# A change to a kernel

A Trainium2 kernel in raw Bass. Each change is traced through the code before it is run; then its result is given, and at the end why.

## The inputs

The reference program's inputs, by name, type and shape:

~~~text
x: float32 [4, 1024, 256]
ctx_1024: float32 [4, 77, 256]
mask_BxS2_bk0: bool [4, 77]
L0_attn_Wq: float32 [128, 256]
L0_attn_bq: float32 [128]
L0_attn_Wk: float32 [128, 256]
L0_attn_bk: float32 [128]
L0_attn_Wv: float32 [128, 256]
L0_attn_bv: float32 [128]
L0_attn_Wo: float32 [256, 128]
L0_attn_bo: float32 [256]
L0_xattn_w_q: float32 [256, 256]
L0_xattn_b_q: float32 [256]
L0_xattn_w_kv: float32 [256, 512]
L0_xattn_b_kv: float32 [512]
L0_xattn_w_out: float32 [256, 256]
L0_xattn_b_out: float32 [256]
L0_ffn_ln_g: float32 [256]
L0_ffn_ln_b: float32 [256]
L0_ffn_w1: float32 [1024, 256]
L0_ffn_w2: float32 [256, 1024]
L1_attn_Wq: float32 [256, 256]
L1_attn_bq: float32 [256]
L1_attn_Wk: float32 [256, 256]
L1_attn_bk: float32 [256]
L1_attn_Wv: float32 [256, 256]
L1_attn_bv: float32 [256]
L1_attn_Wo: float32 [256, 256]
L1_attn_bo: float32 [256]
L1_attn_conv_w: float32 [16, 16, 3]
L1_attn_conv_b: float32 [16]
L1_xattn_ln_x_g: float32 [256]
L1_xattn_ln_x_b: float32 [256]
L1_xattn_ln_l_g: float32 [256]
L1_xattn_ln_l_b: float32 [256]
L1_xattn_q_gamma: float32 [64]
L1_xattn_k_gamma: float32 [64]
L1_xattn_W_q: float32 [256, 256]
L1_xattn_W_kv: float32 [256, 512]
L1_xattn_W_out: float32 [256, 256]
L1_xattn_b_out: float32 [256]
L1_ffn_gate_w: float32 [8, 256]
L1_ffn_w_gate: float32 [8, 256, 352]
L1_ffn_w_up: float32 [8, 256, 352]
L1_ffn_w_down: float32 [8, 352, 256]
L1_ffn_sw_gate: float32 [256, 704]
L1_ffn_sw_up: float32 [256, 704]
L1_ffn_sw_down: float32 [704, 256]
~~~

## The kernel

This version passes the check below. Parts that the changes do not touch are left out, as marked.

~~~python
import math
from contextlib import ExitStack
import concourse.bass as bass
from concourse import mybir
F32 = mybir.dt.float32
F32R = mybir.dt.float32r
BF16 = mybir.dt.bfloat16
F16 = mybir.dt.float16
I32 = mybir.dt.int32
U32 = mybir.dt.uint32
ALU = mybir.AluOpType
ACT = mybir.ActivationFunctionType
AXIS = mybir.AxisListType
P = 128
B = 4
S = 1024
D = 256
DC = D // P
TB = S // P
# ... lines 20 to 24 left out
BANK = 512
class Count:
    def __init__(self, sem):
        self.sem = sem
        self.base = PRIME
    def at(self, n):
        return self.base + n
# ... lines 32 to 72 left out
class Norm:
    def __init__(self, core, sb):
        self.core = core
# ... lines 76 to 82 left out
        self.xT = sb("ln_xT", [P, DC, S], F32)
# ... lines 84 to 104 left out
    core = n.core
# ... lines 106 to 109 left out
    core = n.core
# ... lines 111 to 115 left out
    core = n.core
# ... lines 117 to 126 left out
    core = n.core
# ... lines 128 to 149 left out
    core = n.core
# ... lines 151 to 158 left out
def norm_scalar(a, n, b, gain=None, shift=None, bank0=4):
    core = n.core
    for u in range(2):
        for c in range(DC):
            bank = (bank0 + 2 * u + c) * BANK
            a.wait_ge(n.turned.sem, n.turned.at(4 * b + 2 * u + c + 1))
            dst = n.xT[:, c, u * HALF:(u + 1) * HALF]
            if gain is None:
                a.activation(dst, core.PS[:, bank:bank + HALF], ACT.Copy).then_inc(n.xT_ready.sem, 1)
# ... lines 168 to 203 left out
def stage_causal_attention(core, w):
    nc, PS, X = core.nc, core.PS, core.X
# ... lines 206 to 209 left out
    v_summed = c("v_summed")
# ... lines 211 to 221 left out
    mixed = c("mixed")
    mixT_ready = c("mixT_ready")
    projected = c("projected")
    inverted = c("inverted")
    added = c("added")
    residual = c("residual")
    with ExitStack() as ctx:
# ... lines 229 to 231 left out
        wq, wk, wv = (sb(k, [P, DC, P], F32) for k in ("wq", "wk", "wv"))
# ... lines 233 to 236 left out
        V = sb("V", [P, TB, P], F32)
# ... lines 238 to 251 left out
        with nc.Block() as block:
            @block.sync
            def _(sp):
                for dst, src in ((wq[:], chunked(w["Wq"])), (wk[:], chunked(w["Wk"])), (wv[:], chunked(w["Wv"])),
# ... lines 256 to 266 left out
            def _(t):
                with t.Fori(0, B) as b:
# ... lines 269 to 272 left out
                    for k, weight in enumerate((wq, wk)):
                        for half in range(2):
                            bank = (2 * k + half) * BANK
                            for ch in range(DC):
                                last = t.matmul(PS[:, bank:bank + HALF], weight[:, ch, :],
                                                n.xT[:, ch, half * HALF:(half + 1) * HALF],
                                                start=ch == 0, stop=ch == DC - 1)
                            last.then_inc(qk_summed.sem, 1)
                    for tile in range(TB):
                        col = 4 * BANK + tile * P
                        for ch in range(DC):
                            last = t.matmul(PS[:, col:col + P], n.xT[:, ch, tile * P:(tile + 1) * P], wv[:, ch, :],
                                            start=ch == 0, stop=ch == DC - 1)
                        if tile % 4 == 3:
                            last.then_inc(v_summed.sem, 1)
# ... lines 288 to 312 left out
                    def mix(j):
# ... lines 314 to 316 left out
                        t.wait_ge(mixT_ready.sem, mixT_ready.at(TB * b + j))
                        for k in range(j + 1):
                            last = t.matmul(mix_at(j), V[:, k, :], probsT[j % 2][:, k, :], start=k == 0, stop=k == j)
                        last.then_inc(mixed.sem, 1)
                    def project(j):
                        t.wait_ge(mixT_ready.sem, mixT_ready.at(TB * b + j + 1))
                        t.wait_ge(added.sem, added.at(TB * b + j))
# ... lines 324 to 334 left out
            def _(a):
                with a.Fori(0, B) as b:
                    a.wait_ge(v_summed.sem, v_summed.at(2 * b))
# ... lines 338 to 353 left out
                    for j in range(TB + 2):
                        if 0 <= j - 1 < TB:
# ... lines 356 to 358 left out
                            a.activation(probsT[(j - 1) % 2][:, 0:k, :].rearrange("p k q -> p (k q)"),
                                         turned_at(0, k), ACT.Copy).then_inc(probsT_lo.sem, 1)
                        if j < TB:
                            exps(j)
                        if 0 <= j - 2 < TB:
                            a.wait_ge(mixed.sem, mixed.at(TB * b + j - 1))
                            a.wait_ge(projected.sem, projected.at(TB * b + j - 3))
                            a.activation(mixT[j % 2][:], mix_at(j - 2), ACT.Copy).then_inc(mixT_ready.sem, 1)
            @block.vector
            def _(v):
                norm_vector(v, n, 0)
                v.wait_ge(loaded.sem, loaded.at(16 * LOADS))
                with v.Fori(0, B) as b:
# ... lines 372 to 378 left out
                    for half in range(2):
                        bank = (4 + half) * BANK
                        v.wait_ge(v_summed.sem, v_summed.at(2 * b + 1 + half))
                        v.tensor_tensor(V[:, 4 * half:4 * half + 4, :],
                                        PS[:, bank:bank + HALF].rearrange("p (t d) -> p t d", t=4),
                                        bv[:].unsqueeze(1).to_broadcast([P, 4, P]), ALU.add).then_inc(v_ready.sem, 1)
                    for j in range(TB + 3):
# ... lines 386 to 399 left out
                        if 0 <= j - 3 < TB:
# ... lines 401 to 405 left out
                            v.scalar_tensor_tensor(X[:, TB * b + i, :], out_at(i), inv_sum[:, i:i + 1],
                                                   X[:, TB * b + i, :], ALU.mult, ALU.add).then_inc(added.sem, 1)
                            v.wait_ge(added.sem, added.at(TB * b + i + 1))
# ... lines 409 to 413 left out
    for k in (v_summed, q_ready, k_ready, v_ready):
# ... lines 415 to 417 left out
    for k in (scored, masked, max_ready, probs_ready, turned_lo, probsT_lo, mixed, mixT_ready, projected, inverted,
              added, residual):
        k.passed(TB * B)
def stage_context_attention(core, w):
    nc, PS, X = core.nc, core.PS, core.X
    c = core.count
    H, HD = 16, 16
    HC = H // DC
    U = DC * TB
    ALL = U * B
    TILES = TB * B
    PARTS = 3
    WIDTH = PARTS * HD + 1
# ... lines 431 to 440 left out
    v_left = c("v_left")
# ... lines 442 to 453 left out
    mixed = c("mixed")
# ... lines 455 to 458 left out
    mixT_ready = c("mixT_ready")
    projected = c("projected")
    added = c("added")
    with ExitStack() as ctx:
# ... lines 463 to 473 left out
        V = sb("V", [Z, B, H, WIDTH], BF16)
# ... lines 475 to 498 left out
        with nc.Block() as block:
# ... lines 500 to 547 left out
            def _(t):
# ... lines 549 to 555 left out
                def columns(b, k, bank):
                    half, m = k // 2, k % 2
                    t.wait_ge(n.xT_ready.sem, n.xT_ready.at(4 * b + 4))
                    for ch in range(DC):
                        last = t.matmul(bank, wq[:, ch, m * P:(m + 1) * P],
                                        n.xT[:, ch, half * HALF:(half + 1) * HALF], start=ch == 0, stop=ch == DC - 1)
# ... lines 562 to 576 left out
                def mix_values(u):
# ... lines 578 to 583 left out
                    for h in range(HC):
                        for part in range(2):
                            last = t.matmul(mix_at(u)[:, h, :], probsT[u % KEEP][0:Z, part * HC + h, :],
                                            V[:, b, ch * HC + h, :], start=part == 0, stop=part == 1)
                    last.then_inc(mixed.sem, 1)
                def turn_mix(tile):
                    t.wait_ge(normalized.sem, normalized.at(2 * tile + 2))
                    t.wait_ge(mixT_ready.sem, mixT_ready.at(tile))
# ... lines 592 to 595 left out
                def project(tile):
                    t.wait_ge(mixT_ready.sem, mixT_ready.at(tile + 1))
                    t.wait_ge(added.sem, added.at(tile))
# ... lines 599 to 627 left out
                for u in range(ALL + TAIL):
# ... lines 629 to 639 left out
                    if b + 1 < B and (at in NORM_FILL or at in Q_FILL):
                        if u % 2:
                            t.wait_ge(added.sem, added.at((u - 9) // 2 + 1))
                        else:
                            t.wait_ge(mixT_ready.sem, mixT_ready.at((u - 8) // 2 + 1))
# ... lines 645 to 649 left out
            def _(a):
                def move_norm(b, k, bank):
# ... lines 652 to 654 left out
                    a.activation(n.xT[:, ch, half * HALF:(half + 1) * HALF], bank, ACT.Copy).then_inc(n.xT_ready.sem, 1)
# ... lines 656 to 661 left out
                def value_part(i):
                    return V[:, :, :, i * HD:(i + 1) * HD]
                def mixT_copy(tile):
                    a.wait_ge(mix_turned.sem, mix_turned.at(tile + 1))
                    a.wait_ge(projected.sem, projected.at(tile))
                    a.activation(mixT[:].rearrange("p c q -> p (c q)"), mixT_bank, ACT.Copy).then_inc(mixT_ready.sem, 1)
# ... lines 668 to 671 left out
                def high(u):
# ... lines 673 to 675 left out
                    a.activation(halves[u % KEEP][:, 0, :, 0:Z], probs[u % KEEP][:].rearrange("p a h z -> p (a h) z"),
                                 ACT.Copy).then_inc(probs_high.sem, 1)
# ... lines 678 to 681 left out
                a.activation(value_part(0), values[:], ACT.Copy).then_inc(v_split[0].sem, 1)
                for k in range(4):
                    move_queries(0, k, PS[:, k * BANK:(k + 1) * BANK])
                a.wait_ge(v_left.sem, v_left.at(1))
                a.activation(value_part(1), values[:], ACT.Copy).then_inc(v_split[1].sem, 1)
# ... lines 687 to 698 left out
            def _(v):
# ... lines 700 to 710 left out
                v.memset(V[:, :, :, PARTS * HD:WIDTH], 1.0).then_inc(values_ready.sem, 1)
                v.memset(lift[:], LIFT).then_inc(values_ready.sem, 1)
                v.wait_ge(v_split[0].sem, v_split[0].at(1))
                v.tensor_tensor(values[:], values[:], V[:, :, :, 0:HD], ALU.subtract).then_inc(v_left.sem, 1)
# ... lines 715 to 743 left out
                def add(tile):
                    v.wait_ge(biased.sem, biased.at(4 * (tile // TB) + 4))
                    v.wait_ge(projected.sem, projected.at(tile + 1))
                    v.tensor_tensor(X[:, tile, :], out_bank, X[:, tile, :], ALU.add).then_inc(added.sem, 1)
# ... lines 748 to 759 left out
                for u in range(ALL + TAIL):
# ... lines 761 to 763 left out
                    if u == 0:
                        v.wait_ge(v_split[1].sem, v_split[1].at(1))
                        v.tensor_tensor(V[:, :, :, 2 * HD:3 * HD], values[:], V[:, :, :, HD:2 * HD], ALU.subtract)\
# ... lines 767 to 787 left out
    for k in (*v_split, v_left):
# ... lines 789 to 796 left out
    for k in (mix_turned, mixT_ready, projected, added):
# ... lines 798 to 819 left out
        self.core, self.flat, self.ranks = core, A, ranks
# ... lines 821 to 847 left out
    PS, units = q.core.PS, q.units
# ... lines 849 to 872 left out
    PS, units = q.core.PS, q.units
# ... lines 874 to 921 left out
class Search:
    ROUNDS = 31
    WIDE = 16
    LIFT = 2.0 ** 107
    def __init__(self, core, sb, name, largest, ranks, result, scratch):
        self.core, self.ranks, self.largest = core, ranks, largest
# ... lines 928 to 947 left out
        both = scratch[0][:].bitcast(BF16)
# ... lines 949 to 976 left out
        bank = 0 if r < self.WIDE or r % 2 == 0 else 2
# ... lines 978 to 1120 left out
def quantile_scale(core, tag, A, largest, step, inv_step, signed=None):
    nc, PS = core.nc, core.PS
# ... lines 1123 to 1224 left out
        self.core, self.values, self.up, self.out1 = core, values, up, out1
# ... lines 1226 to 1252 left out
    nc, PS, X = core.nc, core.PS, core.X
# ... lines 1254 to 1583 left out
def stage_conv_attention(core, w):
    nc, PS, X = core.nc, core.PS, core.X
# ... lines 1586 to 1588 left out
    H, HD = 16, 16
    PARTS = 3
    WIDE = 64
    U = TB * H
    ALL = U * B
    PAIRS = U // 2
# ... lines 1595 to 1601 left out
    v_summed = c("v_summed")
# ... lines 1603 to 1608 left out
    v_left = c("v_left")
# ... lines 1610 to 1624 left out
    mixed = c("mixed")
# ... lines 1626 to 1632 left out
    mixT_ready = c("mixT_ready")
    projected = c("projected")
    added = c("added")
    with ExitStack() as ctx:
# ... lines 1637 to 1639 left out
        wq, wk, wv, wo = (sb(k, [P, DC, D], F32) for k in ("wq", "wk", "wv", "wo"))
# ... lines 1641 to 1646 left out
        V = sb("V", [P, TB, H, WIDE], BF16)
# ... lines 1648 to 1669 left out
        def value_part(side, i):
            return V[:, :, side * 8:(side + 1) * 8, i * HD:(i + 1) * HD]
        def value_whole(side):
            return n.xT[:, side, :].rearrange("p (t h e) -> p t h e", t=TB, e=HD)
# ... lines 1674 to 1682 left out
        with nc.Block() as block:
            @block.sync
            def _(sp):
                heads = P // HD
                for dst, src in ((wk[:], chunked(w["Wk"])), (wq[:], chunked(w["Wq"])), (wv[:], chunked(w["Wv"])),
# ... lines 1688 to 1755 left out
            def _(t):
# ... lines 1757 to 1773 left out
                def mix_values(p):
# ... lines 1775 to 1780 left out
                    for k in range(TB):
                        for part in range(2):
                            last = t.matmul(mix_bank[part * WIDE:(part + 1) * WIDE, at:at + 2 * P], V[:, k, h, :],
# ... lines 1784 to 1794 left out
                def turn_mix(b, k):
                    groups = GROUPS * (b + 1) - (1 if k < 2 else 0)
                    t.wait_ge(normalized.sem, normalized.at(groups))
                    if k % 2:
                        t.wait_ge(mixT_ready.sem, mixT_ready.at(4 * b + k))
# ... lines 1800 to 1804 left out
                def project(b, k, groups):
                    t.wait_ge(normalized.sem, normalized.at(groups))
                    t.wait_ge(mixT_ready.sem, mixT_ready.at(4 * b + 4))
                    if k:
                        t.wait_ge(added.sem, added.at(4 * b + k))
# ... lines 1810 to 1821 left out
                def columns(b, k, weight, bank, done):
                    m, half = k // 2, k % 2
                    t.wait_ge(n.xT_ready.sem, n.xT_ready.at(4 * b + 4))
                    for ch in range(DC):
                        last = t.matmul(bank, weight[:, ch, m * P:(m + 1) * P],
                                        n.xT[:, ch, half * HALF:(half + 1) * HALF], start=ch == 0, stop=ch == DC - 1)
                    last.then_inc(done.sem, 1)
                def values(k, bank):
                    for i in range(2):
                        for ch in range(DC):
                            last = t.matmul(bank[:, i * D:(i + 1) * D], n.xT[:, ch, (2 * k + i) * P:(2 * k + i + 1) * P],
                                            wv[:, ch, :], start=ch == 0, stop=ch == DC - 1)
                    last.then_inc(v_summed.sem, 1)
                def bank(i):
                    return PS[:, i * BANK:(i + 1) * BANK]
# ... lines 1837 to 1848 left out
                for u in range(ALL + TAIL):
# ... lines 1850 to 1852 left out
                    if u >= MIX_LAG + 4 and (u - MIX_LAG - 4) % 4 == 0 and (u - MIX_LAG - 4) // 4 < GROUPS * B:
                        if b and at in (5, 9):
                            t.wait_ge(mixT_ready.sem, mixT_ready.at(4 * (b - 1) + (at - 1) // 2))
                        elif b and at in (13, 17):
                            t.wait_ge(added.sem, added.at(4 * (b - 1) + (at - 9) // 2))
                        elif b + 1 < B and at - 1 in NORM_FILL:
                            t.wait_ge(n.xT_ready.sem, n.xT_ready.at(4 * (b + 1) + NORM_FILL[at - 1] + 1))
                        elif b + 1 < B and at - 1 in Q_FILL:
                            t.wait_ge(q_whole.sem, q_whole.at(4 * (b + 1) + Q_FILL[at - 1] + 1))
                        elif b + 1 < B and at - 1 in K_FILL:
                            t.wait_ge(k_ready.sem, k_ready.at(4 * (b + 1) + K_FILL[at - 1] + 1))
                        elif b + 1 < B and at - 1 in V_FILL:
# ... lines 1865 to 1887 left out
            def _(a):
                def tap(hh, ch, k):
# ... lines 1890 to 1896 left out
                    a.activation(tap_of[:, ch, :], K[b % 2][:, ch, k:S + k], ACT.Copy,
                                 scale=taps[:, ch, 3 * h + k:3 * h + k + 1]).then_inc(tapped.sem, 1)
                def high(hh, ch):
                    a.wait_ge(scored.sem, scored.at(TB * (hh - 1)))
                    a.wait_ge(tap_three.sem, tap_three.at(DC * hh + ch + 1))
                    a.activation(KH[hh % 2][:, ch, :], KC[:, ch, :], ACT.Copy).then_inc(key_high.sem, 1)
# ... lines 1903 to 1906 left out
                def high_probs(u):
# ... lines 1908 to 1910 left out
                    a.activation(halves[u % 4][:, 0, :], scores_at(u), ACT.Copy, scale=LIFT)\
                        .then_inc(probs_high.sem, 1)
                def move_mixT(group):
# ... lines 1914 to 1918 left out
                    a.activation(group_mixT[:], mix_bank, ACT.Copy).then_inc(mixT_moved.sem, 1)
                def move_norm(b, k, bank):
# ... lines 1921 to 1924 left out
                    a.activation(n.xT[:, ch, half * HALF:(half + 1) * HALF], bank, ACT.Copy).then_inc(n.xT_ready.sem, 1)
# ... lines 1926 to 1932 left out
                def move_turned(b, k):
                    a.wait_ge(mix_turned.sem, mix_turned.at(4 * b + k + 1))
                    a.activation(K[b % 2][:, :, 1 + 2 * k * P:1 + (2 * k + 2) * P],
                                 back_bank.rearrange("p (c q) -> p c q", c=DC), ACT.Copy).then_inc(mixT_ready.sem, 1)
                def queries(b, j):
# ... lines 1938 to 1941 left out
                    a.activation(QH[:, :, cols], Q[:, :, cols], ACT.Copy).then_inc(q_high.sem, 1)
                def values(b, side, part):
                    if part == 0:
                        a.wait_ge(v_ready.sem, v_ready.at(4 * b + 4))
                        if b:
                            a.wait_ge(mixed.sem, mixed.at(PAIRS * b - (0 if side else PAIRS // 2)))
                    else:
                        a.wait_ge(v_left.sem, v_left.at(2 * b + side + 1))
                    a.activation(value_part(side, part), value_whole(side), ACT.Copy).then_inc(v_split[part].sem, 1)
# ... lines 1951 to 1993 left out
            def _(v):
                norm_vector(v, n, 0)
                for tile in range(TB):
                    v.memset(V[:, tile, :, PARTS * HD:PARTS * HD + 1], 1.0)
                    last = v.memset(V[:, tile, :, PARTS * HD + 1:WIDE], 0.0)
# ... lines 1999 to 2042 left out
                def move_values(b, k, bank):
                    v.wait_ge(v_summed.sem, v_summed.at(4 * b + k + 1))
                    for i in range(2):
                        cols = slice((2 * k + i) * P, (2 * k + i + 1) * P)
                        last = v.tensor_tensor(n.xT[:, :, cols], bank[:, i * D:(i + 1) * D]
# ... lines 2048 to 2050 left out
                def values_left(b, side):
                    v.wait_ge(v_split[0].sem, v_split[0].at(2 * b + side + 1))
                    v.tensor_tensor(value_whole(side), value_whole(side), value_part(side, 0), ALU.subtract)\
                        .then_inc(v_left.sem, 1)
# ... lines 2055 to 2058 left out
                def add(b, k):
# ... lines 2060 to 2062 left out
                    v.tensor_tensor(rows, back_bank.rearrange("p (i d) -> p i d", i=2), rows, ALU.add)\
                        .then_inc(added.sem, 1)
# ... lines 2065 to 2136 left out
    for k in (q_summed, k_summed, v_summed, q_whole, k_ready, v_ready, mix_turned, mixT_ready, projected, added, biased):
# ... lines 2138 to 2146 left out
    for i, k in enumerate(turned):
        k.passed(32 * len(range(i, PAIRS * B, 3)))
    mixed.passed(PAIRS * B)
    for k in (mixT_moved, mix_back, sums_ready, inverted, parts_added, normalized):
        k.passed(GROUPS * B)
    for k in (*v_split, v_left):
# ... lines 2153 to 2155 left out
def stage_latent_attention(core, w):
    nc, PS, X = core.nc, core.PS, core.X
    c = core.count
    H, HD = 4, 64
    U = H * TB
    PAIRS = U // 2
# ... lines 2162 to 2167 left out
    PARTS = 3
# ... lines 2169 to 2175 left out
    raw_ready = c("raw_ready")
# ... lines 2177 to 2184 left out
    v_summed = c("v_summed")
    v_high, v_left, v_middle, v_low = c("v_high"), c("v_left"), c("v_middle"), c("v_low")
# ... lines 2187 to 2194 left out
    mixed = c("mixed")
    inverted = c("inverted")
    mixT_ready = c("mixT_ready")
    projected = c("projected")
    added = c("added")
    with ExitStack() as ctx:
        def sb(name, shape, dt=F32):
            return ctx.enter_context(nc.sbuf_tensor("e_" + name, shape, dt))
        wqk, wv = sb("wqk", [P, DC, 2 * D]), sb("wv", [P, DC, D])
# ... lines 2204 to 2217 left out
        V = sb("V", [P, TB, H, PARTS * HD], BF16)
# ... lines 2219 to 2223 left out
        with ExitStack() as pre:
# ... lines 2225 to 2231 left out
            xT = tmp("xT", [P, DC, B * Z])
            ctx_raw = tmp("raw", [Z, B, H, HD])
            ctx_left = tmp("left", [Z, B, H, HD])
# ... lines 2235 to 2237 left out
            with nc.Block() as block:
                @block.sync
                def _(sp):
                    sp.dma_start(rows[:], w["ctx"].rearrange("b z d -> z b d")).then_inc(rows_in.sem, 16)
                    for dst, src in ((x_gain[:], w["ln_x_g_col"]), (x_shift[:], w["ln_x_b_col"]),
                                     (wqk[:, :, D:2 * D], chunked(w["W_kv"])[:, :, 0:D]),
                                     (wv[:], chunked(w["W_kv"])[:, :, D:2 * D])):
# ... lines 2245 to 2326 left out
                def _(t):
# ... lines 2328 to 2334 left out
                    for b in range(B):
                        bank = PS[0:Z, (2 + b) * BANK:(3 + b) * BANK]
                        for cols, weight in ((slice(0, D), wqk[:, :, D:2 * D]), (slice(D, 2 * D), wv[:])):
                            for ch in range(DC):
                                last = t.matmul(bank[:, cols], xT[:, ch, b * Z:(b + 1) * Z], weight[:, ch, :],
# ... lines 2340 to 2349 left out
                def _(a):
                    a.wait_ge(ctx_loaded.sem, ctx_loaded.at(16 * 4))
                    for ch in range(DC):
                        a.wait_ge(ctx_pe.sem, ctx_pe.at(ch + 1))
                        a.activation(xT[:, ch, :], PS[:, ch * BANK:ch * BANK + B * Z], ACT.Identity,
                                     bias=x_shift[:, ch:ch + 1], scale=x_gain[:, ch:ch + 1]).then_inc(ctx_act.sem, 1)
                    for b in range(B):
                        a.wait_ge(ctx_pe.sem, ctx_pe.at(DC + b + 1))
                        bank = PS[0:Z, (2 + b) * BANK:(3 + b) * BANK]
                        a.activation(ctx_values[:, b, :, 0:HD], bank[:, D:2 * D].rearrange("z (h e) -> z h e", h=H),
                                     ACT.Copy).then_inc(ctx_act.sem, 1)
                    a.wait_ge(ctx_vec.sem, ctx_vec.at(5 * B))
                    a.activation(ctx_values[:, :, :, HD:2 * HD], ctx_left[:], ACT.Copy).then_inc(ctx_act.sem, 1)
                    for b in range(B):
                        a.wait_ge(ctx_pe.sem, ctx_pe.at(DC + B + b + 1))
                        a.activation(ctx_KH[:, b, :, 0:Z],
                                     PS[:, b * BANK:b * BANK + H * Z].rearrange("p (h z) -> p h z", h=H), ACT.Copy,
# ... lines 2367 to 2383 left out
        left = [sb(f"v_left{i}", [P, H, HD]) for i in range(2)]
# ... lines 2385 to 2391 left out
        def bank(i):
            return PS[:, i * BANK:(i + 1) * BANK]
        def turned_qk(j, part):
            return bank(2 + 2 * (j % 2) + part).rearrange("p (h q) -> p h q", h=H)
        def out_at(i):
            return PS[:, 7 * BANK + i * D:7 * BANK + (i + 1) * D]
        def split(u):
# ... lines 2399 to 2405 stand in the diff
                sp.wait_ge(cleared.sem, cleared.at(6))
                for g in range(ALL):
                    p, i = g // 2, g % 2
                    if i == 0 and p >= 2:
                        sp.wait_ge(mixed.sem, mixed.at(p - 1))
                    sp.wait_ge(probs_low.sem, probs_low.at(g + 1))
                    sp.dma_start_transpose(probsT[p % 2][:, :, i, :], halves[g % 3][:].rearrange("p a s -> p (a s)"))\
                        .then_inc(turned[g % 4].sem, 16)
            @block.tensor
            def _(t):
# ... lines 2416 to 2422 left out
                    last.then_inc(n.turned.sem, 1)
                def multiply_qk(b, j):
                    t.wait_ge(n.xT_ready.sem, n.xT_ready.at(4 * b + 4))
                    if j >= 2:
                        t.wait_ge(raw_ready.sem, raw_ready.at(TB * b + j - 1))
                    for ch in range(DC):
                        last = t.matmul(bank(j % 2), n.xT[:, ch, j * P:(j + 1) * P], wqk[:, ch, :], start=ch == 0,
# ... lines 2430 to 2441 stand in the diff
                    t.wait_ge(unit_ready.sem, unit_ready.at(TB * b + j + 1))
                    t.wait_ge(probs_ready.sem, probs_ready.at(U * b))
                    if j >= 2:
                        t.wait_ge(qk_ready.sem, qk_ready.at(2 * (TB * b + j) - 2))
                    for part in range(2):
                        for h in range(H):
                            twice = unit[j % 2][:, part * H + h, :, :].rearrange("p a e -> p (a e)")
                            last = t.transpose(turned_qk(j, part)[:, h, :], twice, core.ident[:])
                    last.then_inc(qk_turned.sem, 1)
                def scores(b, u):
                    j, h = split(u)
# ... lines 2453 to 2459 stand in the diff
                    query = QS[:, h, j * P:(j + 1) * P]
                    for half in range(2):
                        cols = slice(half * HALF, (half + 1) * HALF)
                        t.matmul(scores_at(u)[:, cols], query, KH[:, h, cols], start=True, stop=False)
                        t.matmul(scores_at(u)[:, cols], query, KL[:, h, cols], start=False, stop=True)
                    t.matmul(scores_at(u)[:, S:W], query, ctx_KH[:, b, h, :], start=True, stop=False)
                    t.matmul(scores_at(u)[:, S:W], query, ctx_KL[:, b, h, :], start=False, stop=True)\
                        .then_inc(scored.sem, 1)
                def mix_values(b, p):
                    h, pair = p % H, PAIRS * b + p
# ... lines 2470 to 2473 left out
                    t.wait_ge(mixT_ready.sem, mixT_ready.at(pair))
                    def moving(part, k):
                        return probsT[pair % 2][:, part * KB + k, :, :].rearrange("p i q -> p (i q)")
                    for k in range(TB):
                        for part in range(2):
                            t.matmul(mix_bank, V[:, k, h, 0:2 * HD], moving(part, k), start=k + part == 0, stop=False)
# ... lines 2480 to 2482 left out
                    for k in range(TB):
                        for part in range(2):
                            t.matmul(mix_bank[part * HD:(part + 1) * HD, :], V[:, k, h, 2 * HD:3 * HD],
# ... lines 2486 to 2490 left out
                def project(b, p):
                    pair = PAIRS * b + p
                    t.wait_ge(mixT_ready.sem, mixT_ready.at(pair + 1))
                    t.wait_ge(added.sem, added.at(2 * pair))
# ... lines 2495 to 2497 left out
                def behind(b, u):
                    if u >= 7 and u % 2 and (u - 7) // 2 < PAIRS:
                        project(b, (u - 7) // 2)
                    if u >= 5 and u % 2 and (u - 5) // 2 < PAIRS:
                        mix_values(b, (u - 5) // 2)
                for b in range(B):
                    for s in range(STEPS):
                        if b:
                            behind(b - 1, U + s)
                        if s == 0:
                            for k in range(4):
# ... lines 2509 to 2523 stand in the diff
                for i in range(3):
                    g.memset(halves[i][:, :, W:WP], 0.0).then_inc(cleared.sem, 1)
                def invert(b, j):
                    g.wait_ge(sizes.sem, sizes.at(TB * b + j + 1))
                    g.tensor_scalar(floor[:, j, :], size[:, j, :], 1.0 / HD, RMS_FLOOR, ALU.mult, ALU.max)\
                        .then_inc(floored.sem, 1)
# ... lines 2530 to 2533 left out
                def values_low(b, j):
                    g.wait_ge(v_middle.sem, v_middle.at(TB * b + j + 1))
                    g.tensor_tensor(V[:, j, :, 2 * HD:3 * HD], left[j % 2][:], V[:, j, :, HD:2 * HD], ALU.subtract)\
                        .then_inc(v_low.sem, 1)
# ... lines 2538 to 2564 left out
                        g.tensor_tensor(n.tmp3[:], n.tmp[:], core.minus_half[:, 0:TB], ALU.pow)\
                            .then_inc(n.pow_steps.sem, 1)
                    if step == 6:
                        g.tensor_tensor(n.rstd[:], n.tmp3[:], n.tmp2[:], ALU.mult).then_inc(n.rstd_ready.sem, 1)
                for b in range(B):
                    for s in range(STEPS):
                        if s < TB:
# ... lines 2572 to 2581 stand in the diff
                        if b + 1 < B and 23 <= u < 23 + TB:
                            add_bias(TB * (b + 1) + u - 23)
            @block.scalar
            def _(a):
                def move_norm(b, k):
                    half, ch = k // 2, k % 2
                    a.wait_ge(n.turned.sem, n.turned.at(4 * b + k + 1))
                    a.wait_ge(v_summed.sem, v_summed.at(TB * b))
                    a.activation(n.xT[:, ch, half * HALF:(half + 1) * HALF], bank(k), ACT.Identity,
                                 bias=l_shift[:, ch:ch + 1], scale=l_gain[:, ch:ch + 1]).then_inc(n.xT_ready.sem, 1)
                def move_raw(b, j):
# ... lines 2593 to 2595 left out
                    a.activation(raw[j % 3][:].rearrange("p g e -> p (g e)"), bank(j % 2), ACT.Copy)\
                        .then_inc(raw_ready.sem, 1)
                    a.wait_ge(sizes.sem, sizes.at(TB * b + j))
                    a.wait_ge(raw_ready.sem, raw_ready.at(TB * b + j + 1))
                    a.activation(square[:], raw[j % 3][:], ACT.Square).then_inc(squared.sem, 1)
                def qk_copy(b, j):
                    cols = slice(j * P, (j + 1) * P)
                    a.wait_ge(qk_turned.sem, qk_turned.at(TB * b + j + 1))
                    a.wait_ge(scored.sem, scored.at(U * b))
                    a.activation(QS[:, :, cols], turned_qk(j, 0), ACT.Copy, scale=q_gamma[:, 0:1])\
                        .then_inc(q_high.sem, 1)
# ... lines 2607 to 2615 stand in the diff
                    a.activation(V[:, j, :, HD:2 * HD], left[j % 2][:], ACT.Copy).then_inc(v_middle.sem, 1)
                def copy_mix(pair):
                    a.wait_ge(mixed.sem, mixed.at(pair + 1))
                    a.wait_ge(projected.sem, projected.at(pair - 1))
                    a.activation(mixT[pair % 2][:].rearrange("p i q -> p (i q)"), mix_bank, ACT.Copy)\
                        .then_inc(mixT_ready.sem, 1)
                def exps(g):
# ... lines 2623 to 2628 left out
                def high(g):
# ... lines 2630 to 2632 left out
                    a.activation(halves[g % 3][:, 0, 0:W], probs[g % 3][:], ACT.Copy).then_inc(probs_high.sem, 1)
                def behind(b, u):
                    if u >= 6 and u % 2 == 0 and (u - 6) // 2 < PAIRS:
                        copy_mix(PAIRS * b + (u - 6) // 2)
                for b in range(B):
                    for s in range(STEPS):
                        if b:
                            behind(b - 1, U + s)
                        if s == 0:
                            for k in range(4):
# ... lines 2643 to 2661 stand in the diff
                def normalize_qk(b, j):
                    v.wait_ge(inverse.sem, inverse.at(TB * b + j + 1))
                    v.wait_ge(qk_turned.sem, qk_turned.at(TB * b + j - 1))
                    v.wait_ge(raw_ready.sem, raw_ready.at(TB * b + j + 1))
                    v.tensor_tensor(unit[j % 2][:], raw[j % 3][:].unsqueeze(2).to_broadcast([P, G8, 2, HD]),
                                    inv[:, j, :].unsqueeze(2).unsqueeze(3).to_broadcast([P, G8, 2, HD]), ALU.mult)\
                        .then_inc(unit_ready.sem, 1)
# ... lines 2669 to 2672 left out
                                           QS[HD:P, :, cols].bitcast(F32), ALU.mult, ALU.subtract)\
                        .then_inc(qk_ready.sem, 1)
                    v.wait_ge(k_high.sem, k_high.at(TB * b + j + 1))
                    v.scalar_tensor_tensor(KL[:, :, cols], turned_qk(j, 1), k_gamma[:, 0:1],
                                           KH[:, :, cols].bitcast(F32), ALU.mult, ALU.subtract)\
                        .then_inc(qk_ready.sem, 1)
                def add_squares(b, j):
# ... lines 2680 to 2688 stand in the diff
                    v.wait_ge(scored.sem, scored.at(g + 1))
                    v.tensor_tensor(scores_at(u)[:, S:W], scores_at(u)[:, S:W], lowered[:, b, :], ALU.add)\
                        .then_inc(masked.sem, 1)
                    v.wait_ge(masked.sem, masked.at(g + 1))
                    v.tensor_reduce(own_neg_max[g % 2][:], scores_at(u), AXIS.X, ALU.max, negate=True)\
                        .then_inc(own_max.sem, 1)
                    v.wait_ge(own_max.sem, own_max.at(g + 1))
# ... lines 2696 to 2698 left out
                def invert(pair):
                    v.wait_ge(probs_ready.sem, probs_ready.at(2 * pair + 2))
                    v.wait_ge(added.sem, added.at(2 * pair - 6))
                    v.reciprocal(inv_sum[pair % 4][:], sums[pair % 2][:]).then_inc(inverted.sem, 1)
                def add(pair):
                    b, p = pair // PAIRS, pair % PAIRS
# ... lines 2705 to 2707 left out
                    v.wait_ge(added.sem, added.at(2 * pair))
                    for i in range(2):
                        tile = X[:, TB * b + 2 * (p // H) + i, :]
                        v.scalar_tensor_tensor(tile, out_at(i), inv_sum[pair % 4][:, i:i + 1], tile, ALU.mult,
                                               ALU.add).then_inc(added.sem, 1)
# ... lines 2713 to 2724 left out
                def behind(b, u):
                    if u >= 2 and u % 2 == 0 and (u - 2) // 2 < PAIRS:
                        invert(PAIRS * b + (u - 2) // 2)
                    if u >= 7 and u % 2 and (u - 7) // 2 < PAIRS:
                        add(PAIRS * b + (u - 7) // 2)
                for b in range(B):
                    for s in range(STEPS):
                        if b:
# ... lines 2733 to 2747 stand in the diff
                            stats(b + 1, 2 * u - 15)
                        if b + 1 < B and 11 <= u < 15:
                            aggregate(b + 1, 2 * u - 22)
# ... lines 2751 to 2757 stand in the diff
    qk_ready.passed(2 * TILES)
    for k in (qk_summed, raw_ready, squared, sizes, floored, inverse, unit_ready, qk_turned, q_high, k_high, v_summed,
              v_high, v_left, v_middle, v_low, biased):
        k.passed(TILES)
    for k in (scored, masked, own_max, max_ready, probs_ready, probs_high, probs_low, added):
        k.passed(ALL)
    for k in turned:
        k.passed(16 * ALL // 4)
    for k in (mixed, inverted, mixT_ready, projected):
        k.passed(PAIRS * B)
def stage_expert_ffn(core, w, out):
    nc, PS, X = core.nc, core.PS, core.X
# ... lines 2770 to 2811 left out
    with ExitStack() as ctx:
# ... lines 2813 to 2815 left out
        at = base
# ... lines 2817 to 2849 left out
        xT = [tmp(f"xT{i}", [P, DC, S]) for i in range(2)]
# ... lines 2851 to 2856 left out
        before_f, before = tmp("before_f", [P, P]), tmp("before", [P, P], BF16)
# ... lines 2858 to 2880 left out
        def split_high(a, n):
            gate(core, a, weight_in[n], weight_in[n].at(16))
            a.activation(WH[:, split_order[n], :], raw[split_order[n]][:], ACT.Copy).then_inc(weight_high.sem, 1)
# ... lines 2884 to 2892 left out
        def high_part(a, j):
# ... lines 2894 to 2896 left out
            a.activation(WH[:, net, cols], raw[net][:, cols], ACT.Copy).then_inc(part_high.sem, 1)
# ... lines 2898 to 2924 left out
        CHOSEN, PLACED, STEPS = 12, 27, 38
# ... lines 2926 to 2936 left out
        def y_free(eng, k):
            if k >= B0:
                eng.wait_ge(b_added.sem, b_added.at(k - B0 + 1))
            elif k >= R0:
                eng.wait_ge(y_kept.sem, y_kept.at(k - R0 + 1))
            elif k >= 0:
                eng.wait_ge(a_added.sem, a_added.at(k + 1))
        gathered = [T[6], T[2], T[0], T[1]]
        with nc.Block() as block:
# ... lines 2946 to 3036 left out
            def _(t):
# ... lines 3038 to 3056 left out
                def up(k):
                    if k == 0:
                        t.wait_ge(weight_low.sem, weight_low.at(1))
                    if k == R0:
                        t.wait_ge(part_low.sem, part_low.at(PIECES))
                        t.wait_ge(route.sem, route.at(STEPS))
# ... lines 3063 to 3106 left out
                for b in range(B):
# ... lines 3108 to 3119 left out
                    for j in range(TB):
                        for ch in range(DC):
                            col = 7 * BANK + (TB * b + j) * E
                            last = t.matmul(PS[:, col:col + E], xT[b % 2][:, ch, j * P:(j + 1) * P],
# ... lines 3124 to 3138 left out
            def _(a):
                def high_x(k):
                    a.wait_ge(x_turned.sem, x_turned.at(k + 1))
                    a.wait_ge(upped.sem, upped.at(k - 1))
                    a.activation(xTH[k % 2][:].rearrange("p c q -> p (c q)"), xT_bank, ACT.Copy).then_inc(x_high.sem, 1)
                def keep_y(k):
# ... lines 3145 to 3150 left out
                    a.activation(T[r % 2][:], y_bank(k), ACT.Copy).then_inc(y_kept.sem, 1)
                for b in range(B):
                    for u in range(2):
                        for ch in range(DC):
# ... lines 3155 to 3157 left out
                            a.activation(xT[b % 2][:, ch, u * HALF:(u + 1) * HALF], PS[:, bank:bank + HALF], ACT.Copy)\
# ... lines 3159 to 3161 left out
                for i in range(K + 3):
# ... lines 3163 to 3171 left out
                    if i == 3 * EARLY:
                        a.wait_ge(route.sem, route.at(STEPS))
# ... lines 3174 to 3181 left out
                    if 0 <= i - 1 < K:
                        a.wait_ge(h_turned.sem, h_turned.at(i))
                        a.wait_ge(downed.sem, downed.at(i - 1))
                        a.activation(hTH[:].rearrange("p c q -> p (c q)"), hT_bank, ACT.Copy).then_inc(h_high.sem, 1)
            @block.vector
            def _(v):
# ... lines 3188 to 3216 left out
                def pick_experts():
                    v.wait_ge(const_built.sem, const_built.at(10))
                    v.wait_ge(gated.sem, gated.at(B))
                    left = logits
                    for i in range(2):
                        below = (shifted, lowered)[i]
                        step(v, v.tensor_reduce(top[i][:], left, AXIS.X, ALU.max))
                        step(v, v.tensor_tensor(below[:], left, per_tile(top[i][:]), ALU.subtract))
# ... lines 3225 to 3228 left out
                        if i == 0:
                            step(v, v.scalar_tensor_tensor(masked[:], pick[0][:], NEG, shifted[:], ALU.mult, ALU.add))
                            left = masked[:]
# ... lines 3232 to 3272 left out
                for i in range(K + 3):
# ... lines 3274 to 3285 left out
                    if i == 6:
                        weigh_picks(v)
                        assert k == STEPS, k
# ... lines 3289 to 3301 left out
        core = Core(nc, ctx)
        def sb(name, shape, dt=F32):
            return ctx.enter_context(nc.sbuf_tensor(name, shape, dt))
        core.X = sb("residual_stream", [P, NT, D])
        core.PS = ctx.enter_context(nc.psum_tensor("psum", [P, 8 * BANK], F32))
        core.ident = sb("ident", [P, P])
        core.causal = sb("causal", [P, P])
        core.cross_mask = sb("cross_mask", [P, Z])
        core.head_rows = sb("head_rows", [P, 8])
        core.minus_half = sb("minus_half", [P, 64])
        core.ones = sb("ones", [P, P])
        core.expert_rows = nc.dram_tensor("expert_rows", ((2 * NT + 7) * P, D), F32, kind="Internal").ap()
# ... lines 3314 to 3362 left out
~~~

## The check

Each version is built for the chip and then run in the instruction-level simulator with its race detector on. The run must end, and the outputs must be finite and agree with the reference within bounds. A version can fail by a data race, a semaphore race, a deadlock, NaN or inf, wrong values, a read of memory that it has not written, or a refusal by the build. The simulator fills memory that was never written with NaN and refuses most reads of bytes that still belong to an earlier tile. The race detector takes semaphore waits and drains, with what follows from them, as order. Queue order serves between TensorE's matmuls and transposes, except in the row-tile case below; on another engine it does not order a compute instruction's write after an earlier compute instruction's read, whatever the distance. It also counts as data races, when nothing orders them, two engines on one PSUM bank and 32-partition quadrant, reads included; two matmuls from different row tiles of one tiling mode into one bank and quadrant; and two Pool instructions in which different Q7 cores both read or both write the same 16 partitions, the cores being counted from each operand's start partition. A wait on an engine's compute instruction covers its earlier compute instructions. Most reads of SBUF or PSUM bytes last written under another tensor's name are refused, padding included.

## Change 1, to the kernel above

~~~diff
--- before.py
+++ after.py
@@ -2399,7 +2399,10 @@
             return 2 * (u // (2 * H)) + u % 2, (u // 2) % H
         def unit_turned(g):
             return turned[g % 4].at(16 * (g // 4 + 1))
-        STEPS = TB + 6
+        STEPS = TB + 3
+        def value_at(j):
+            at = (6 + j // 2 % 2) * BANK + j % 2 * D
+            return PS[:, at:at + D]
         with nc.Block() as block:
             @block.sync
             def _(sp):
@@ -2430,12 +2433,13 @@
                                         stop=ch == DC - 1)
                     last.then_inc(qk_summed.sem, 1)
                 def multiply_v(b, j):
-                    if j < 2:
-                        t.wait_ge(raw_ready.sem, raw_ready.at(TB * b + TB))
+                    if j < 4:
+                        t.wait_ge(mixT_ready.sem, mixT_ready.at(PAIRS * b))
+                        t.wait_ge(added.sem, added.at(U * b))
                     else:
-                        t.wait_ge(v_left.sem, v_left.at(TB * b + j - 1))
+                        t.wait_ge(v_left.sem, v_left.at(TB * b + j // 2 * 2 - 2))
                     for ch in range(DC):
-                        last = t.matmul(bank(j % 2)[:, 0:D], n.xT[:, ch, j * P:(j + 1) * P], wv[:, ch, :],
+                        last = t.matmul(value_at(j), n.xT[:, ch, j * P:(j + 1) * P], wv[:, ch, :],
                                         start=ch == 0, stop=ch == DC - 1)
                     last.then_inc(v_summed.sem, 1)
                 def turn_qk(b, j):
@@ -2453,7 +2457,6 @@
                     g = U * b + u
                     if u == 0:
                         t.wait_ge(qk_ready.sem, qk_ready.at(2 * TB * (b + 1)))
-                        t.wait_ge(v_left.sem, v_left.at(TB * (b + 1)))
                         t.wait_ge(cleared.sem, cleared.at(3))
                     if u >= 2:
                         t.wait_ge(probs_ready.sem, probs_ready.at(g - 1))
@@ -2509,15 +2512,15 @@
                                 turn_norm(b, k)
                         if s < TB:
                             multiply_qk(b, s)
-                        elif s < TB + 4:
-                            multiply_v(b, 2 * (s - TB))
-                            multiply_v(b, 2 * (s - TB) + 1)
                         if 0 <= s - 3 < TB:
                             turn_qk(b, s - 3)
                     for u in range(U):
                         scores(b, u)
+                        if u < 4:
+                            multiply_v(b, 2 * u)
+                            multiply_v(b, 2 * u + 1)
                         behind(b, u)
-                for s in range(STEPS):
+                for s in range(6):
                     behind(B - 1, U + s)
             @block.gpsimd
             def _(g):
@@ -2572,10 +2575,10 @@
                             invert(b, s)
                             if b == 0:
                                 add_bias(s)
-                        if TB <= s < TB + 4:
-                            values_low(b, 2 * (s - TB))
-                            values_low(b, 2 * (s - TB) + 1)
                     for u in range(U):
+                        if 2 <= u < 6:
+                            values_low(b, 2 * u - 4)
+                            values_low(b, 2 * u - 3)
                         low(U * b + u)
                         if b + 1 < B and 15 <= u < 22:
                             rstd_step(b + 1, u - 15)
@@ -2607,9 +2610,9 @@
                     a.activation(KH[:, :, cols], turned_qk(j, 1), ACT.Copy, scale=k_gamma[:, 0:1])\
                         .then_inc(k_high.sem, 1)
                 def value_high(b, j):
-                    a.wait_ge(v_summed.sem, v_summed.at(TB * b + j + 1))
+                    a.wait_ge(v_summed.sem, v_summed.at(TB * b + j // 2 * 2 + 2))
                     a.wait_ge(mixed.sem, mixed.at(PAIRS * b))
-                    a.activation(V[:, j, :, 0:HD], bank(j % 2)[:, 0:D].rearrange("p (h e) -> p h e", h=H), ACT.Copy)\
+                    a.activation(V[:, j, :, 0:HD], value_at(j).rearrange("p (h e) -> p h e", h=H), ACT.Copy)\
                         .then_inc(v_high.sem, 1)
                 def value_middle(b, j):
                     a.wait_ge(v_left.sem, v_left.at(TB * b + j + 1))
@@ -2643,19 +2646,19 @@
                                 move_norm(b, k)
                         if s < TB:
                             move_raw(b, s)
-                        if TB <= s < TB + 4:
-                            value_high(b, 2 * (s - TB))
-                            value_high(b, 2 * (s - TB) + 1)
                         if 0 <= s - 3 < TB:
                             qk_copy(b, s - 3)
-                        if TB <= s < TB + 4:
-                            value_middle(b, 2 * (s - TB))
-                            value_middle(b, 2 * (s - TB) + 1)
                     for u in range(U):
                         behind(b, u)
                         exps(U * b + u)
+                        if u < 4:
+                            value_high(b, 2 * u)
+                            value_high(b, 2 * u + 1)
                         high(U * b + u)
-                for s in range(STEPS):
+                        if 1 <= u < 5:
+                            value_middle(b, 2 * u - 2)
+                            value_middle(b, 2 * u - 1)
+                for s in range(6):
                     behind(B - 1, U + s)
             @block.vector
             def _(v):
@@ -2680,9 +2683,9 @@
                     v.wait_ge(squared.sem, squared.at(TB * b + j + 1))
                     v.tensor_reduce(size[:, j, :], square[:], AXIS.X, ALU.add).then_inc(sizes.sem, 1)
                 def value_left(b, j):
-                    v.wait_ge(v_high.sem, v_high.at(TB * b + j + 1))
+                    v.wait_ge(v_high.sem, v_high.at(TB * b + j // 2 * 2 + 2))
                     v.wait_ge(v_low.sem, v_low.at(TB * b + j - 1))
-                    v.tensor_tensor(left[j % 2][:], bank(j % 2)[:, 0:D].rearrange("p (h e) -> p h e", h=H),
+                    v.tensor_tensor(left[j % 2][:], value_at(j).rearrange("p (h e) -> p h e", h=H),
                                     V[:, j, :, 0:HD], ALU.subtract).then_inc(v_left.sem, 1)
                 def maximum(b, u):
                     g = U * b + u
@@ -2733,15 +2736,15 @@
                             behind(b - 1, U + s)
                         if 0 <= s - 2 < TB:
                             normalize_qk(b, s - 2)
-                        if TB <= s < TB + 4:
-                            value_left(b, 2 * (s - TB))
-                            value_left(b, 2 * (s - TB) + 1)
                         if 0 <= s - 3 < TB:
                             qk_low(b, s - 3)
                         if s < TB:
                             add_squares(b, s)
                     for u in range(U):
                         maximum(b, u)
+                        if 1 <= u < 5:
+                            value_left(b, 2 * u - 2)
+                            value_left(b, 2 * u - 1)
                         behind(b, u)
                         if b + 1 < B and 8 <= u < 12:
                             stats(b + 1, 2 * u - 16)
@@ -2751,7 +2754,7 @@
                             aggregate(b + 1, 2 * u - 21)
                         if b + 1 < B and 22 <= u < 22 + TB:
                             apply(b + 1, u - 22)
-                for s in range(STEPS):
+                for s in range(6):
                     behind(B - 1, U + s)
     n.done(B, True)
     cleared.passed(6)
~~~

### Trace

1. The hunks, in order.
- Hunk 1: `STEPS` falls from 14 to 11 (TB = 8). `value_at(j)` places j = 0,1 and 4,5 in the halves of bank 6, and j = 2,3 and 6,7 in bank 7.
- Hunk 2: `multiply_v` writes `value_at(j)`. It waits on mixT_ready and added for j < 4, and on v_left by pairs after that.
- Hunk 3: `scores` loses its v_left wait at u == 0.
- Hunk 4: tensor queue: values move to u = 0..3, after `scores`; the final tail is 6 steps.
- Hunk 5: Pool: `values_low` moves to u = 2..5, before `low`.
- Hunks 6 and 7: scalar: `value_high` moves to u = 0..3, between `exps` and `high`, and waits per pair. `value_middle` moves to u = 1..4, after `high`. The tail is 6 steps.
- Hunks 8 to 10: vector: `value_left` moves to u = 1..4, after `maximum`, and waits v_high per pair. The tail is 6 steps.

2. Do 11 steps and a 6-step tail finish everything? `turn_qk(b, s - 3)`, `qk_copy` and `qk_low` end at s = 10, which is inside 11. With U = 32 and PAIRS = 16, the last `mix_values` is at u = 35 (s = 3), the last `copy_mix` at u = 36 (s = 4), and the last `project` and `add` at u = 37 (s = 5). `range(6)` reaches s = 5, so the final counts are complete.

3. Are banks 6 and 7 free when values start in batch b? `out_at` is bank 7, its two halves 256 columns each. The definition of `mix_bank` is left out; `bank(i)` for i = 0,1 and `turned_qk` use banks 0 to 5. For j = 0..3, `mixT_ready.at(PAIRS * b)` covers every `copy_mix` of the earlier batch, which is its read of `mix_bank`. `added.at(U * b)` covers every `out_at` read, because each pair increments added twice and 16 pairs make 32. So for b = 1 the values 16 and 32 are required, and both producers ran by s = 5 of this batch's preamble. Both old readers are ordered before the writes.

4. Can the two halves of one bank collide while one is being read? The scalar wait for j = 0 and for j = 1 is `v_summed.at(TB * b + 2)`, so no read begins before both matmul groups finish. The vector wait is v_high at 2, so scalar has finished both reads of bank 6 before vector starts on it. For j = 4, the tensor queue waits `v_left.at(TB * b + 2)`, i.e. both vector reads of bank 6; j = 5 waits on 2 as well. For j = 6,7 the wait is 4, covering bank 7. Engine pairs on one bank stay apart, as the Trainium skill's PSUM page requires by bank and quadrant.

5. Does the second group's `start` spoil the first half? The PSUM page says the first flag clears bits over the whole bank but not data. Group j has finished both ch passes before j + 1 starts, and nothing accumulates into it later. Each output is 256 fp32 columns, half a bank. This closes.

6. Does `mix_values(b, 0)` at u = 5 overwrite bank 6 too early, or read V too early? V low for j = 6,7 is written by Pool at u = 5. Since mixing needs all eight tiles, it must wait for v_low at `TB * (b + 1)`. The lines 2470 to 2473 holding its waits are left out. The printed wait `mixT_ready.at(pair)` does not cover v_low for the first pair. An ordering only through `low` of units 0 and 1 would no longer cover values, because Pool now runs those `low` calls before `values_low`. This point rests on an unprinted line; v_low has its own semaphore. If that wait is present, v_low 8 implies v_middle 8, then v_left 8, then v_high 8: V is whole and banks 6 and 7 are read out. `project(0)` at u = 7 follows on the same queue.

7. Is the removed v_left wait in `scores` needed for banks 0 and 1? Values no longer use them. Their last users are the qk products read by `move_raw(7)` at s = 7. `qk_ready.at(2 * TB * (b + 1))` needs `qk_low(7)`, which waits `k_high.at(TB * b + 8)`, a scalar instruction at s = 10, after `move_raw(7)`. A wait on an engine's compute instruction covers its earlier compute instructions, so the reads are ordered. The removed `raw_ready` wait served the same banks and is covered by the same chain.

8. Do the queues deadlock in the first trips of a batch?
- Tensor: scores 0, v 0,1, scores 1, v 2,3, scores 2 (probs_ready 1), v 4,5 (v_left 2), scores 3 (probs_ready 2), v 6,7 (v_left 4).
- Scalar u = 0: exps 0, high-values 0,1, `high(0)`. u = 1: exps 1, high-values 2,3, `high(1)`, then middle 0,1, needing v_left 1 and 2.
- Vector u = 1: maximum 1, then left 0,1, needing v_high 2 from scalar u = 0.
- Vector u = 2: maximum 2 needs scores 2, which needs exps 0. left 2,3 needs v_high 4 and v_low 1 and 2.
- Pool u = 2: values_low 0,1 needs v_middle 1 and 2, from scalar u = 1. Before it stand `low(0)` and `low(1)`, fed by `high(1)`, which precedes middle 0,1.
Every edge points backwards.

9. Middle and last trips: vector u = 3 needs v_low 3 and 4; Pool u = 3 supplies them after `low(2)`, from middle 2,3 of scalar u = 2, which needs vector u = 2. Vector u = 4 needs v_low 5 and 6, from Pool u = 4 and scalar u = 3. Scalar u = 4 does middle 6,7; Pool u = 5 does low values 6,7. Is this held by the transposing DMA? `sp.wait_ge(mixed.sem, mixed.at(p - 1))` first binds for p = 2, unit 4, needing the mix at tensor u = 5. Halves have three slots, so unit 4's DMA blocks `high` only at unit 7. Scalar has passed middle 6,7 at u = 4 by then. No cycle is found.

10. Are `left` slots and V safe? `left[j % 2]` for j = 2 waits v_low 1, i.e. Pool has read tile 0, and Pool had waited for scalar's middle read. Across batches j = 0 waits `v_low.at(TB * b - 1)`, which is tile 6 of the earlier batch. V is rewritten after `mixed.at(PAIRS * b)`; vector and Pool accesses follow v_high and v_middle.

11. Does the later value product lose n.xT? `move_norm` for batch b + 1 waits `v_summed.at(TB * (b + 1))`, which is all eight products of batch b. They now finish at u = 3, well before that. `multiply_v` follows the xT_ready waits of `multiply_qk` on one queue.

12. Operands: Pool touches only SBUF (`left`, V). Vector has one PSUM input with V in SBUF. Scalar reads PSUM into bf16 SBUF. All are legal, and no name is read before its writer.

13. Nothing printed fails. The riskiest access is bank 6 written by `multiply_v` and again by `mix_values(b, 0)`. The first is closed by the mixT_ready wait, the second by a v_low wait that the left-out lines would have to hold. The forecast is a pass, with a data race on V as the remaining risk.

Verdict before the run: it passes the check (chance of passing: 85 in 100).

### Result

The version passed the check.

## Why change 1 passed

A near version failed with a data race:

~~~text
PsumBankConflict: PSUM bank conflict (core 0): Activation READ(psum) and the earlier PE WRITE(psum) both use PSUM bank 6, partitions 0-31, and nothing orders them: the earlier instruction is PE instruction #13858 and engine Activation is only synchronized with PE instructions through #13856.
Prior Instruction I-35360 :  PE Matmult out=[dt.float32@psum_set+3328:[[4096, 128], [1, 256]]] in=[dt.float32@e_wv_set+256:[[512, 128], [1, 256]], dt.float32@e_ln_xT_set+1152:[[2048, 128], [1, 128]]] start_tensor_calc=False stop_tensor_calc=True tile_size=(128, 128) tile_position=(0, 0)  update:S[v_summed]++1
[cut]
~~~

From that version to this one:

~~~diff
--- before.py
+++ after.py
@@ -2402,5 +2402,5 @@
         STEPS = TB + 3
         def value_at(j):
-            at = (6 + j % 4 // 2) * BANK + j % 2 * D
+            at = (6 + j // 2 % 2) * BANK + j % 2 * D
             return PS[:, at:at + D]
         with nc.Block() as block:
@@ -2438,5 +2438,5 @@
                         t.wait_ge(added.sem, added.at(U * b))
                     else:
-                        t.wait_ge(v_left.sem, v_left.at(TB * b + j - 3))
+                        t.wait_ge(v_left.sem, v_left.at(TB * b + j // 2 * 2 - 2))
                     for ch in range(DC):
                         last = t.matmul(value_at(j), n.xT[:, ch, j * P:(j + 1) * P], wv[:, ch, :],
@@ -2611,5 +2611,5 @@
                         .then_inc(k_high.sem, 1)
                 def value_high(b, j):
-                    a.wait_ge(v_summed.sem, v_summed.at(TB * b + j + 1))
+                    a.wait_ge(v_summed.sem, v_summed.at(TB * b + j // 2 * 2 + 2))
                     a.wait_ge(mixed.sem, mixed.at(PAIRS * b))
                     a.activation(V[:, j, :, 0:HD], value_at(j).rearrange("p (h e) -> p h e", h=H), ACT.Copy)\
@@ -2684,5 +2684,5 @@
                     v.tensor_reduce(size[:, j, :], square[:], AXIS.X, ALU.add).then_inc(sizes.sem, 1)
                 def value_left(b, j):
-                    v.wait_ge(v_high.sem, v_high.at(TB * b + j + 1))
+                    v.wait_ge(v_high.sem, v_high.at(TB * b + j // 2 * 2 + 2))
                     v.wait_ge(v_low.sem, v_low.at(TB * b + j - 1))
                     v.tensor_tensor(left[j % 2][:], value_at(j).rearrange("p (h e) -> p h e", h=H),
~~~

The riskiest place is two value tiles sharing a PSUM bank. `value_at` puts j = 0,1 in the halves of bank 6, 2,3 in bank 7, 4,5 in bank 6 again, 6,7 in bank 7. The tensor queue may still be writing the second half when scalar starts reading the first.

`v_summed.at(TB * b + j // 2 * 2 + 2)` closes that: for j = 0 and j = 1 alike scalar waits for 2, so both groups are complete. `v_high.at(TB * b + j // 2 * 2 + 2)` likewise keeps vector out until scalar has read both halves. `v_left.at(TB * b + j // 2 * 2 - 2)` makes j = 4 wait for both vector reads of bank 6.

The near version waited per tile: `v_summed.at(TB * b + j + 1)`. Its message names a PE write at psum offset 3328 = 6 * 512 + 256, the second half of bank 6, incrementing v_summed, against an Activation read of bank 6. That fits `value_high` of the even tile, synchronized only through #13856, two instructions before #13858, which is one DC = 2 group earlier. The `value_at` line itself is equivalent: `j % 4 // 2` equals `j // 2 % 2`. The deciding rule, two engines on one bank and quadrant, comes from the PSUM page and the message.

On a chip. No chip run of this version is shown, and a pass in the simulator leaves that open.

The trace in hindsight. The forecast was right. Step 4 decided it: pair waits keep the three engines off one bank. In step 8, "scores 2 (probs_ready 1)" and "scores 3 (probs_ready 2)" agree with `probs_ready.at(g - 1)`, so those hold. In step 9, "Halves have three slots, so unit 4's DMA blocks `high` only at unit 7" also recounts correctly. 

Step 6 rested on left-out lines of `mix_values`, and step 3 on the unprinted `mix_bank`. The pass settles, for the simulator, that V is complete before mixing and that banks 6 and 7 are free.

To carry over. When two tiles are packed into one PSUM bank, check that each reader on another engine waits for every write to that bank and quadrant, not just for its own half, and that the next reader and writer wait by the same unit.
